# A change to a kernel

A Trainium2 kernel in Tile for eight cores. Each change is traced through the code before it is run; then its result is given, and at the end why.

## The inputs

From the reference program:

~~~python
kernel_name = 'mk_metaformer_d1_conv_nchw128_570e5f'
~~~

The reference program's inputs, by name, type and shape, before any split over the cores:

~~~text
x: bfloat16 [32, 128, 110, 110]
L0_conv_conv_w: bfloat16 [1, 128, 7, 7]
L0_conv_conv_b: bfloat16 [1]
L0_conv_bn_g: bfloat16 [1]
L0_conv_bn_b: bfloat16 [1]
L0_conv_bn_m: bfloat16 [1]
L0_conv_bn_v: bfloat16 [1]
L0_conv_w_qkv: bfloat16 [384, 128]
L0_conv_b_qkv: bfloat16 [384]
L0_conv_w_o: bfloat16 [128, 128]
L0_conv_b_o: bfloat16 [128]
L0_conv_ln1_g: bfloat16 [128]
L0_conv_ln1_b: bfloat16 [128]
L0_conv_w1: bfloat16 [256, 128]
L0_conv_b1: bfloat16 [256]
L0_conv_w2: bfloat16 [128, 256]
L0_conv_b2: bfloat16 [128]
L0_conv_ln2_g: bfloat16 [128]
L0_conv_ln2_b: bfloat16 [128]
L0_ffn_gate_w: bfloat16 [64, 128]
L0_ffn_gate_b: bfloat16 [64]
L0_ffn_weight1: bfloat16 [64, 129, 512]
L0_ffn_weight2: bfloat16 [64, 513, 128]
~~~

## The kernel

This version passes the check below. Parts that the changes do not touch are left out, as marked.

~~~python
import numpy as np
from concourse import bass, mybir
from concourse.libnrt import (
    PhysicalAddress,
    get_dma_mask_from_physical,
    logical_to_physical_core_id,
)
F32 = mybir.dt.float32
BF = mybir.dt.bfloat16
I32 = mybir.dt.int32
U32 = mybir.dt.uint32
U16 = mybir.dt.uint16
AF = mybir.ActivationFunctionType
OP = mybir.AluOpType
AX = mybir.AxisListType
GROUPS = [list(range(8))]
NR = 4
C = 128
H = 110
NPIX = H * H
K = 768
NSTEP = 11
CH = 22
T_ATT, T_DEN, T_FRO, T_TAI, T_STO, T_SET = 128.5e3, 60e3, 88e3, 70e3, 14e3, 8e3
HV = ((0, 384), (384, 768))
BIG = 30000.0
def input_shard_spec():
    ax = ("core_a", "core_b", "hbm")
    return {
        "x": (ax, None, None, None),
        "L0_ffn_weight1": (ax, None, None),
        "L0_ffn_weight2": (ax, None, None),
    }
def _positions():
    pos = np.arange(NPIX, dtype=np.float32)[:, None]
    div = np.exp(np.arange(0, C, 2, dtype=np.float32) * -(np.log(10000.0) / C)).astype(np.float32)
    pe = np.zeros((NPIX, C), dtype=np.float32)
    pe[:, 0::2] = np.sin(pos * div)
    pe[:, 1::2] = np.cos(pos * div)
    return np.ascontiguousarray(pe.reshape(H, H, C).transpose(1, 0, 2).reshape(NPIX, C))
class Kern:
    def __init__(self, tc, ins, outs):
        self.tc, self.nc, self.ins, self.out = tc, tc.nc, ins, outs[0]
    def const(self, name, arr, dt):
        nc = self.nc
        arr = np.ascontiguousarray(arr, dtype=np.float32)
        if dt == BF:
            import ml_dtypes
            arr = arr.astype(ml_dtypes.bfloat16)
        d = nc.inline_tensor(arr, name="cst_" + name)
        t = self.cp.tile(list(arr.shape), dt, name="c_" + name)
        nc.sync.dma_start(t[:], d[:])
        return t
    def setup(self):
        nc, ins = self.nc, self.ins
        cp, tp = self.cp, self.tp
        eye = np.eye(128)
        self.ident = self.const("ident", eye, BF)
        self.identf = self.const("identf", eye, F32)
        self.onesb = self.const("onesb", np.ones((128, 128)), BF)
        self.onesf = self.const("onesf", np.ones((128, 128)), F32)
        self.c110 = self.const("c110", np.full((128, 128), 110.0), BF)
        self.cmat = self.const("cmat", eye - 1.0 / 128, F32)
        self.jcol = self.const("jcol", np.full((128, 2), 1.0 / 128), BF)
        self.ltb = self.const("ltb", np.triu(np.ones((H, H)), 1), BF)
        sh = np.zeros((H, 7, H))
        for kx in range(7):
            for w in range(H):
                s = w + 5 * (kx - 3)
                if 0 <= s < H:
                    sh[s, kx, w] = 1
        self.shift = self.const("shift", sh, F32)
        self.mask16 = self.const("mask16", np.equal(np.arange(128)[:, None] % 16, np.arange(16)[None]), F32)
        offs = np.array([[32.0 / 4 ** (it + 1) * j for j in (1, 2, 3)] for it in range(NSTEP)]).reshape(-1)
        self.offs = self.const("offs", np.broadcast_to(offs, (128, 3 * NSTEP)), F32)
        self.iota = self.const("iota", np.broadcast_to(np.arange(K), (128, K)), F32)
        self.iop = self.const("iop", np.arange(128)[:, None], F32)
        self.pos = nc.inline_tensor(self._bf(_positions()), name="cst_pos")
        def eps(v, nm):
            t = cp.tile([128, 1], F32, name=nm)
            nc.vector.memset(t[:], v)
            return t
        self.zero = cp.tile([128, H], F32, name="zero")
        nc.vector.memset(self.zero[:], 0.0)
        self.e5 = eps(1e-5, "e5")
        self.e6 = eps(1e-6, "e6")
        sc = tp.tile([128, 5], BF, name="bnraw")
        for i, nm in enumerate(["conv_b", "bn_g", "bn_b", "bn_m", "bn_v"]):
            nc.sync.dma_start(sc[:, i:i + 1], ins["L0_conv_" + nm][:].unsqueeze(0).to_broadcast([128, 1]))
        sf = tp.tile([128, 5], F32, name="bnf")
        nc.vector.tensor_copy(sf[:], sc[:])
        self.bns = cp.tile([128, 1], F32, name="bns")
        self.bnb = cp.tile([128, 1], F32, name="bnb")
        nc.scalar.activation(self.bns[:], sf[:, 4:5], AF.Sqrt, bias=self.e5[:])
        nc.vector.reciprocal(self.bns[:], self.bns[:])
        nc.vector.tensor_mul(self.bns[:], self.bns[:], sf[:, 1:2])
        nc.vector.tensor_sub(self.bnb[:], sf[:, 0:1], sf[:, 3:4])
        nc.vector.tensor_mul(self.bnb[:], self.bnb[:], self.bns[:])
        nc.vector.tensor_add(self.bnb[:], self.bnb[:], sf[:, 2:3])
        taps = tp.tile([128, 49], BF, name="taps")
        nc.sync.dma_start(taps[:], self.ins["L0_conv_conv_w"][0].rearrange("c a b -> c (a b)"))
        gr = tp.tile([64, 128], BF, name="gr")
        nc.sync.dma_start(gr[:], self.ins["L0_ffn_gate_w"][:, :])
        cat = tp.tile([128, 113], F32, name="cat")
        ps = self.sm([128, 64], BF)
# ... lines 106 to 108 left out
        self.gtf = cp.tile([128, 64], F32, name="gtf")
        nc.vector.tensor_copy(self.gtf[:], cat[:, 49:113])
        psc = self.sm([128, 113], F32)
        nc.tensor.matmul(psc[:], self.cmat[:], cat[:], start=True, stop=True)
        hi = cp.tile([128, 113], BF, name="wchi")
        self.wlo = cp.tile([128, 113], BF, name="wclo")
        nc.vector.tensor_copy(hi[:], psc[:])
        nc.vector.tensor_sub(self.wlo[:], psc[:], hi[:])
        self.whi = hi
    def transposed(self, dst, src, m):
        nc = self.nc
        ps = self.sm([128, 128], BF)
        nc.tensor.transpose(ps[:, :src.shape[0]], src, self.ident[:src.shape[0], :src.shape[0]])
        nc.vector.tensor_copy(dst, ps[:, :m])
    def setup_rest(self):
        nc, ins = self.nc, self.ins
        cp, tp = self.cp, self.tp
        def ldrow(name, n=1):
            t = tp.tile([128, n], BF, name="lr_" + name)
            src = ins[name]
            nc.sync.dma_start(t[:], src[:].rearrange("(n p) -> p n", p=128))
            f = cp.tile([128, n], F32, name="lf_" + name)
            nc.vector.tensor_copy(f[:], t[:])
            return f
# ... lines 133 to 138 left out
        self.be2 = ldrow("L0_conv_ln2_b")
        e8 = np.zeros((64, 4, 128))
        for q in range(4):
            for p in range(128):
                e8[16 * q + p // 8, q, p] = 1
        self.e8 = self.const("e8", e8, F32)
        self.m8 = self.const("m8", np.equal(np.arange(128)[:, None] % 8, np.arange(8)[None]), F32)
        base = np.zeros((64, 11, 8))
        for hf in range(2):
            for i in range(5):
                base[:, hf * 5 + i, :] = (hf * 55 + 11 * i) * H
        base[:, 10, :] = NPIX
        self.ibase = self.const("ibase", base.reshape(64, 88), F32)
        wq = self.ins["L0_conv_w_qkv"]
        bq = self.ins["L0_conv_b_qkv"]
        self.wqk = cp.tile([128, 2, 2, 128], BF, name="wqk")
        self.bqk = cp.tile([128, 2, 2], F32, name="bqk")
        raw = tp.tile([128, 2, 2, 128], BF, name="wqkraw")
        rb = tp.tile([128, 2, 2], BF, name="bqkraw")
        nc.vector.memset(raw[:], 0.0)
        nc.vector.memset(rb[:], 0.0)
        for s in range(2):
            for g in range(2):
                for h in range(4):
                    r0 = s * 128 + (g * 4 + h) * 16
                    nc.sync.dma_start(raw[32 * h:32 * h + 16, s, g, :], wq[r0:r0 + 16, :])
                    nc.sync.dma_start(rb[32 * h:32 * h + 16, s, g:g + 1], bq[r0:r0 + 16].unsqueeze(1))
                self.transposed(self.wqk[:, s, g, :], raw[:, s, g, :], 128)
                yield 1000
        nc.vector.tensor_copy(self.bqk[:], rb[:])
        nc.vector.tensor_scalar(self.bqk[:, 0, :], self.bqk[:, 0, :], 0.25, None, OP.mult)
        kone = self.const("kone", (np.arange(128) % 32 == 16).astype(np.float32)[:, None], F32)
        for g in range(2):
            nc.vector.tensor_add(self.bqk[:, 1, g:g + 1], self.bqk[:, 1, g:g + 1], kone[:])
        wvr = tp.tile([128, 128], BF, name="wvr")
        nc.sync.dma_start(wvr[:], wq[256:384, :])
        self.wv = cp.tile([128, 8, 32], BF, name="wv")
        nc.vector.memset(self.wv[:], 0.0)
        ps = self.sm([128, 128], BF)
        nc.tensor.transpose(ps[:], wvr[:], self.ident[:])
        nc.vector.tensor_copy(self.wv[:, :, 0:16], ps[:].rearrange("p (h d) -> p h d", d=16))
        bvr = tp.tile([128, 128], BF, name="bvr")
        nc.sync.dma_start(bvr[:], bq[256:384].unsqueeze(0).to_broadcast([128, 128]))
        self.bv = cp.tile([128, 8, 32], F32, name="bv")
        nc.vector.memset(self.bv[:], 0.0)
        nc.vector.memset(self.bv[:, :, 16:17], 1.0)
        nc.vector.tensor_copy(self.bv[:, :, 0:16], bvr[:].rearrange("p (h d) -> p h d", d=16))
        wor = tp.tile([128, 128], BF, name="wor")
        nc.sync.dma_start(wor[:], self.ins["L0_conv_w_o"][:, :])
        wop = tp.tile([128, 8, 32], BF, name="wop")
        nc.vector.memset(wop[:], 0.0)
        nc.vector.tensor_copy(wop[:, :, 0:16], wor[:].rearrange("p (h d) -> p h d", d=16))
        self.wo = cp.tile([128, 2, 128], BF, name="wo")
# ... lines 192 to 194 left out
        w1r = tp.tile([128, 2, 128], BF, name="w1r")
        nc.sync.dma_start(w1r[:], self.ins["L0_conv_w1"][:, :].rearrange("(n p) c -> p n c", p=128))
        self.w1 = cp.tile([128, 2, 128], BF, name="w1")
        w2r = tp.tile([128, 256], BF, name="w2r")
        nc.sync.dma_start(w2r[:], self.ins["L0_conv_w2"][:, :])
        self.w2 = cp.tile([128, 2, 128], BF, name="w2")
        for n in range(2):
            self.transposed(self.w1[:, n, :], w1r[:, n, :], 128)
            self.transposed(self.w2[:, n, :], w2r[:, n * 128:(n + 1) * 128], 128)
        w1e, w2e = self.ins["L0_ffn_weight1"], self.ins["L0_ffn_weight2"]
        yield 1000
        self.ew1 = cp.tile([128, 8, 512], BF, name="ew1")
        nc.scalar.dma_start(self.ew1[:], w1e[:, 0:128, :].rearrange("e c h -> c e h"))
        self.ew2 = cp.tile([128, 8, 4, 128], BF, name="ew2")
        for e in range(8):
            nc.scalar.dma_start(self.ew2[:, e], w2e[e, 0:512, :].rearrange("(m p) o -> p m o", p=128))
        yield 2000
        eb = tp.tile([128, 5, 8], BF, name="eb")
        ebr = tp.tile([8, 640], BF, name="ebr")
        nc.scalar.dma_start(ebr[:, 0:512], w1e[:, 128, :])
        nc.scalar.dma_start(ebr[:, 512:640], w2e[:, 512, :])
        for m in range(5):
            self.transposed(eb[:, m, :], ebr[:, m * 128:(m + 1) * 128], 8)
        self.eb1 = cp.tile([128, 8, 4], F32, name="eb1")
        nc.vector.tensor_copy(self.eb1[:], eb[:, 0:4, :].rearrange("p m e -> p e m"))
        self.eb2 = cp.tile([128, 8], F32, name="eb2")
        nc.vector.tensor_copy(self.eb2[:], eb[:, 4, :])
        p = np.arange(128)[:, None, None]
        q = np.arange(4)[None, :, None]
        self.msel = self.const("msel", np.arange(64)[None, None, :] == 16 * q + p // 8, F32)
        self.mneg = cp.tile([128, 6, 8, 32], BF, name="mneg")
        nc.vector.memset(self.mneg[:], 0.0)
        yield 100
    def _bf(self, a):
        import ml_dtypes
        return a.astype(ml_dtypes.bfloat16)
    def sm(self, shape, dt):
        return self.pss.tile(shape, dt, name="sm", tag="sm")
    def sp(self, n=512):
        return self.psx.tile([128, n], F32, name="sp", tag="sp")
    def rsqrt(self, out, v, eps, pool, shape):
        nc = self.nc
        w = pool.tile(shape, F32, name="rq_w")
        t = pool.tile(shape, F32, name="rq_t")
        g = pool.tile(shape, I32, name="rq_g")
        nc.vector.tensor_scalar(w[:], v, eps, None, OP.add)
        nc.vector.tensor_scalar(g[:], w[:].bitcast(I32), 1, None, OP.logical_shift_right)
        nc.vector.tensor_scalar(out[:].bitcast(I32), g[:], -1, 0x5F3759DF, OP.mult, OP.add)
        for _ in range(4):
            nc.vector.scalar_tensor_tensor(t[:], out[:], -0.5, out[:], OP.mult, OP.mult)
            nc.vector.tensor_tensor(t[:], t[:], w[:], OP.mult)
            nc.vector.scalar_tensor_tensor(out[:], t[:], 1.5, out[:], OP.add, OP.mult)
    def dense_ln(self, t, sink):
        nc, tk, wk = self.nc, self.tk, self.wk
        self.cen = cen = tk.tile([128, K], F32, name="cen")
        sq = tk.tile([128, K], BF, name="sq")
        for a, b in HV:
            cps = self.sp(384)
            nc.tensor.matmul(cps[:], self.cmat[:], t[:, a:b], start=True, stop=True)
            nc.scalar.activation(sq[:, a:b], cps[:], AF.Square)
            nc.scalar.activation(cen[:, a:b], cps[:], AF.Copy)
            yield 1000
        vc = self.sp(6)
        for q in range(6):
            nc.tensor.matmul(vc[:, q:q + 1], sq[:, q * 128:(q + 1) * 128], self.jcol[:, 0:1], start=True, stop=True)
        rs = wk.tile([128, 6], F32, name="rs6")
        self.rsqrt(rs, vc[:], 1e-5, wk, [128, 6])
        hi = wk.tile([128, 2, 6], BF, name="rs6b")
# ... lines 263 to 265 left out
        for a, b in HV:
            ps = self.sp(384)
            for q in range(a // 128, b // 128):
                for n in range(2):
                    nc.tensor.matmul(ps[:, q * 128 - a:q * 128 - a + 128], hi[:, n, q:q + 1].to_broadcast([128, 128]), self.ident[:], start=n == 0, stop=n == 1)
            nc.vector.tensor_tensor(cen[:, a:b], cen[:, a:b], ps[:], OP.mult)
            sink(slice(a, b))
            yield 1000
    def front(self, i):
        nc, wk, st = self.nc, self.wk, self.st[i]
        xc = self.xp.tile([128, NPIX], BF, name="xc")
        st["xc"] = xc
        src = self.ins["x"][i].rearrange("c h w -> c (h w)")
        for a in range(5):
            s = slice(a * CH * H, (a + 1) * CH * H)
            nc.sync.dma_start(xc[:, s], src[:, s])
        yield 100
        bst = self.yk.tile([H, H, 6], F32, name="bst", tag="oh")
        held = []
        for g in range(23):
            if g < 22:
                ps = self.sm([H, 5, 128], BF)
                for k in range(5):
                    h = g * 5 + k
                    nc.tensor.transpose(ps[:, k, :], xc[:, h * H:(h + 1) * H], self.ident[:])
                held.append(ps)
            if g:
                ps = held.pop(0)
# ... lines 294 to 296 left out
        v = wk.tile([H, H], F32, name="v_wh")
        r = wk.tile([H, H], F32, name="r_wh")
        nmr = wk.tile([H, H], F32, name="nmr_wh")
        m = wk.tile([H, H], F32, name="t1_wh")
        t = wk.tile([H, H], F32, name="t2_wh")
# ... lines 302 to 306 left out
        nc.vector.tensor_scalar(v[:], v[:], 1.0 / 128, None, OP.mult)
        nc.scalar.activation(t[:], v[:], AF.Sqrt, bias=self.e6[:H])
        nc.vector.reciprocal(r[:], t[:])
        nc.vector.scalar_tensor_tensor(nmr[:], m[:], -0.5, r[:], OP.mult, OP.mult)
        yield 1500
        z = self.zp.tile([H, H, 49], F32, name="z", tag="z")
        for g in range(11):
# ... lines 314 to 321 left out
            nc.scalar.activation(z[:, hs, :], ps[:], AF.Copy)
            nc.gpsimd.tensor_tensor(z[:, hs, :], z[:, hs, :], r[:, hs].unsqueeze(2).to_broadcast([H, 10, 49]), OP.mult)
            yield 500
        ps = self.sm([H, H], F32)
        order = [(3, kx) for kx in range(7)] + [(ky, kx) for ky in (0, 1, 2, 4, 5, 6) for kx in range(7)]
        for n, (ky, kx) in enumerate(order):
            d = 5 * (ky - 3)
            a, b = max(0, -d), min(H, H - d)
            nc.tensor.matmul(ps[:, a:b], self.shift[:, kx, :], z[:, a + d:b + d, ky * 7 + kx], start=n == 0, stop=n == 48)
            if n % 7 == 6:
                yield 1300
        st["conv"] = True
        key = wk.tile([H, H], F32, name="key")
        imp = wk.tile([H, H], F32, name="imp")
        nc.scalar.activation(key[:], ps[:], AF.Gelu, bias=self.bnb[:H], scale=self.bns[:H])
        nc.scalar.activation(imp[:], key[:], AF.Exp, scale=-1.0)
        nc.vector.tensor_scalar(imp[:], imp[:], 1.0, None, OP.add)
        nc.vector.reciprocal(imp[:], imp[:])
        nc.vector.tensor_scalar(key[:], key[:], 17.33, None, OP.min)
        a = wk.tile([H, H], F32, name="a_wh")
        b = self.cy.tile([H, H], F32, name="b_wh")
        a1 = self.cy.tile([H, H], F32, name="a1_wh")
        t = wk.tile([H, H], F32, name="t2_wh")
        s = wk.tile([H, H], F32, name="s_wh")
        kT, aT, bT = (wk.tile([H, H], F32, name=nm) for nm in ("kT", "aT", "bT"))
        def tr(dst, src):
            pt = self.sm([H, H], F32)
            nc.tensor.transpose(pt[:], src[:], self.identf[:H, :H])
            nc.scalar.activation(dst[:], pt[:], AF.Copy)
        tr(kT, key)
# ... lines 352 to 356 left out
        nc.vector.tensor_mul(t[:], t[:], v[:])
        nc.scalar.activation(t[:], t[:], AF.Sqrt, bias=self.e5[:H])
        nc.vector.reciprocal(t[:], t[:])
        nc.vector.tensor_mul(s[:], a1[:], t[:])
        nc.sync.dma_start(st["sdr"][:].rearrange("o (w h) -> (o w) h", h=H), s[:])
        st["a1"], st["b"] = a1, b
        tr(aT, a)
        tr(bT, b)
        yield 1500
        yield from self.select(i, kT)
        yield from self.compact(i, aT, bT)
    def select(self, i, key):
        nc, wk, st = self.nc, self.wk, self.st[i]
        w = 32.0
        lo = wk.tile([128, 1], F32, name="lo")
        th = wk.tile([128, 3], F32, name="th")
        junk = wk.tile([H, H], F32, name="t1_wh")
        nc.vector.memset(lo[:], -0.25)
        for it in range(NSTEP):
            w = w / 4
            nc.vector.tensor_scalar(th[:], self.offs[:, 3 * it:3 * it + 3], lo[:], None, OP.add)
            cnt = wk.tile([H, 3], F32, name="cnt", bufs=2)
            for j in range(3):
                nc.vector.tensor_scalar(junk[:], key[:], th[:H, j:j + 1], None, OP.is_ge, OP.add, accum_out=cnt[:, j:j + 1])
            cb = wk.tile([H, 3], BF, name="cntb", bufs=2)
            nc.vector.tensor_copy(cb[:], cnt[:])
            ps = self.sm([128, 3], F32)
            nc.tensor.matmul(ps[:], self.onesb[:H, :], cb[:], start=True, stop=True)
            yield 1100
            j3 = wk.tile([128, 3], F32, name="j3")
            sc = wk.tile([128, 1], F32, name="sc")
            nc.vector.tensor_scalar(j3[:], ps[:], K - 0.5, None, OP.is_ge, OP.add, accum_out=sc[:])
            nc.vector.scalar_tensor_tensor(lo[:], sc[:], w, lo[:], OP.mult, OP.add)
        hi = wk.tile([128, 1], F32, name="bhi")
        nc.vector.tensor_scalar(hi[:], lo[:], w, None, OP.add)
        mh = wk.tile([H, H], F32, name="mh", tag="key")
        tie = wk.tile([H, H], F32, name="tie", tag="imp")
        cnt = wk.tile([H, 1], F32, name="cnt1")
        cb = wk.tile([H, 2], BF, name="cb2")
        trow = wk.tile([H, H], F32, name="trow", tag="nmr_wh")
        nc.vector.tensor_scalar(mh[:], key[:], hi[:H], None, OP.is_ge, OP.add, accum_out=cnt[:])
        nc.vector.scalar_tensor_tensor(tie[:], key[:], lo[:H], mh[:], OP.is_ge, OP.subtract)
        nc.vector.tensor_copy(cb[:, 0:1], cnt[:])
        nc.vector.tensor_tensor_scan(trow[:], tie[:], self.zero[:H, 0:H], 0.0, OP.add, OP.add)
        nc.vector.tensor_copy(cb[:, 1:2], trow[:, H - 1:H])
        ps = self.sm([128, 2], F32)
        nc.tensor.matmul(ps[:, 0:1], self.onesb[:H, :], cb[:, 0:1], start=True, stop=True)
        nc.tensor.matmul(ps[:H, 1:2], self.ltb[:], cb[:, 1:2], start=True, stop=True)
        yield 1200
        need = wk.tile([128, 1], F32, name="need")
        nc.vector.tensor_scalar(need[:], ps[:, 0:1], -1.0, float(K), OP.mult, OP.add)
        lim = wk.tile([H, 1], F32, name="lim")
        nc.vector.tensor_sub(lim[:], need[:H], ps[:H, 1:2])
        sel = wk.tile([H, H], F32, name="sel", tag="v_wh")
        nc.vector.scalar_tensor_tensor(sel[:], trow[:], lim[:], tie[:], OP.is_le, OP.mult)
        nc.vector.tensor_add(sel[:], mh[:], sel[:])
        rk = wk.tile([H, H], F32, name="rk", tag="a_wh")
        nc.vector.tensor_tensor_scan(rk[:], sel[:], self.zero[:H, 0:H], 0.0, OP.add, OP.add)
        rc = wk.tile([H, 1], BF, name="rc")
        nc.vector.tensor_copy(rc[:], rk[:, H - 1:H])
        ps = self.sm([H, 1], F32)
        nc.tensor.matmul(ps[:], self.ltb[:], rc[:], start=True, stop=True)
        pt = self.sm([H, H], F32)
        nc.tensor.transpose(pt[:], sel[:], self.identf[:H, :H])
        yield 1200
        ce = wk.tile([H, 1], F32, name="ce")
        ci = wk.tile([H, 1], F32, name="ci")
# ... lines 424 to 426 left out
        mask = self.cy.tile([H, H], BF, name="mask")
# ... lines 428 to 431 left out
    def compact(self, i, aT, bT):
        nc, wk, yk, cy, st = self.nc, self.wk, self.yk, self.cy, self.st[i]
        rk, ce, ci, xc = st["rk"], st["ce"], st["ci"], st["xc"]
        A = yk.tile([H, K], BF, name="A")
        D = yk.tile([H, K], BF, name="D")
        oh = yk.tile([H, K], F32, name="oh")
        inn = yk.tile([H, K], BF, name="inn")
        nc.vector.tensor_scalar(A[:], self.iota[:H], ci[:], None, OP.is_ge)
        nc.vector.scalar_tensor_tensor(oh[:], self.iota[:H], ce[:], A[:], OP.is_ge, OP.subtract)
        yield 1500
        for a, b in HV:
            G = self.sm([H, 384], F32)
            nc.tensor.matmul(G[:], rk[:], oh[:, a:b], start=True, stop=True)
            nc.vector.tensor_tensor(D[:, a:b], G[:], self.iota[:H, a:b], OP.is_le)
        yield 1000
        wi = wk.tile([128, 48], F32, name="wi")
        for a, b in HV:
            ps = self.sm([128, 384], F32)
            nc.tensor.matmul(ps[:], self.c110[:H, :], A[:, a:b], start=True, stop=False)
            nc.tensor.matmul(ps[:], self.onesb[:H, :], D[:, a:b], start=False, stop=True)
            w16 = yk.tile([128, 24, 16], F32, name="w16")
            nc.vector.tensor_tensor(w16[:], ps[:].rearrange("p (s q) -> p s q", q=16), self.mask16[:].unsqueeze(1).to_broadcast([128, 24, 16]), OP.mult)
            nc.vector.tensor_reduce(wi[:, a // 16:b // 16], w16[:], AX.X, OP.add)
            yield 1000
        idx16 = wk.tile([128, 48], U16, name="idx16")
        nc.vector.tensor_copy(idx16[:], wi[:])
        xg = cy.tile([128, K, 1], BF, name="xg")
        pj = self.sm([128, 6], F32)
        for q in range(6):
            s = slice(q * 128, (q + 1) * 128)
            nc.tensor.matmul(pj[:, q:q + 1], A[:, s], self.onesb[:H, 0:1], start=True, stop=False)
            nc.tensor.matmul(pj[:, q:q + 1], D[:, s], self.c110[:H, 0:1], start=False, stop=True)
        rowj = self.cy3.tile([128, 6], I32, name="rowj")
        nc.vector.tensor_copy(rowj[:], pj[:])
        pg = yk.tile([128, 6, 128], BF, name="pg")
        for q in range(6):
            nc.gpsimd.indirect_dma_start(
                out=pg[:, q, :], out_offset=None, in_=self.pos[:, :],
                in_offset=bass.IndirectOffsetOnAxis(ap=rowj[:, q:q + 1], axis=0))
        yield 1000
        nc.gpsimd.indirect_copy(xg[:], xc[:], idx16[:], i_know_this_is_slow=True)
        yield 8000
        for a, b in HV:
            col = self.sm([H, 384], F32)
            nc.tensor.matmul(col[:], self.onesb[:H, :H], D[:, a:b], start=True, stop=True)
            nc.vector.tensor_scalar(inn[:, a:b], col[:], self.iop[:H], None, OP.is_equal)
        yield 1000
        tok = cy.tile([128, K], F32, name="tok")
        tokb = cy.tile([128, K], BF, name="tokb")
        for a, b in HV:
            pr = []
            for nm, src in (("pra", aT), ("prb", bT)):
                ps = self.sm([H, 384], F32)
                nc.tensor.matmul(ps[:], src[:], oh[:, a:b], start=True, stop=True)
                p = yk.tile([H, 384], F32, name=nm)
# ... lines 487 to 501 left out
    def dense(self, i):
# ... lines 503 to 505 left out
        cand = self.cy.tile([128, 40], F32, name="cand")
        cix = self.cy.tile([128, 40], U32, name="cix")
        ssum = self.cy.tile([128, 5], F32, name="ssum")
        st["cand"], st["cix"], st["ssum"] = cand, cix, ssum
        def rows(ch):
            xs = self.rp.tile([H, 11, 128], BF, name="xs", tag="rows")
# ... lines 512 to 525 left out
        def expo(sb, n):
            nc.scalar.activation(sb[:], sb[:], AF.Exp, bias=neg[:, n:n + 1], accum_out=ssum[:, n:n + 1])
# ... lines 528 to 548 left out
        neg = self.wk.tile([128, 5], F32, name="neg")
        def scales(n):
            sb = self.lp.tile([128, 1210], F32, name="sb")
            for hf in range(2):
                o = (hf * 55 + 11 * n) * H
                nc.sync.dma_start(sb[64 * hf:64 * hf + 64, :], sdr[:, o:o + 1210].to_broadcast([64, 1210]))
            return sb
# ... lines 556 to 568 left out
    def attend(self, i):
        nc, wk, tk, st = self.nc, self.wk, self.tk, self.st[i]
        tok, tokb, xg = st["tok"], st["tokb"], st["xg"]
        q1 = [tk.tile([128, K], BF, name="q1", tag="q", bufs=2) for _ in range(2)]
        kk = tk.tile([128, 2, K], BF, name="kk")
# ... lines 574 to 580 left out
        va = tk.tile([128, 6, 8, 32], BF, name="va")
        mx = wk.tile([128, 8, 6], F32, name="mx")
        mxc = wk.tile([128, 8, 6], F32, name="mxc")
        q2 = [None, None]
        at = tk.tile([128, 2, K], BF, name="at")
        def values():
            for kc in range(0, 6, 2):
                ps = self.sp(512)
                for j in range(2):
                    nc.tensor.matmul(ps[:, j * 256:(j + 1) * 256], tokb[:, (kc + j) * 128:(kc + j + 1) * 128], self.wv[:].rearrange("p a b -> p (a b)"), start=True, stop=True)
                nc.vector.tensor_tensor(va[:, kc:kc + 2].rearrange("p k a b -> p k (a b)"), ps[:].rearrange("p (k f) -> p k f", k=2), self.bv[:].rearrange("p a b -> p (a b)").unsqueeze(1).to_broadcast([128, 2, 256]), OP.add)
                yield 700
        def scores(lhs, rhs, h, use, cost):
            for c in range(0, 6, 2):
                for n in range(3):
                    def make(c=c, n=n):
                        ps = self.psx.tile([128, 2, 512], F32, name="sp", tag="sp")
                        for j in range(2 if n == 0 else 1):
                            for e in range(2):
                                hr = slice(32 * (h + e), 32 * (h + e) + 32)
                                r0 = (c + j if n == 0 else c + n - 1) * 128
                                dst = ps[:, e, j * 256:j * 256 + 256] if n == 0 else ps[:, e, :]
                                nc.tensor.matmul(dst, lhs[hr, r0:r0 + 128], rhs[hr, 512:768] if n == 0 else rhs[hr, 0:512], start=True, stop=True)
                        return ps
                    yield make, (lambda ps, c=c, n=n: use(ps, c, n)), cost
        def stream(items):
            wait = []
            for make, use, cost in items:
                wait.append((make(), use, cost))
                if len(wait) > 1:
                    ps, u, c = wait.pop(0)
                    u(ps)
                    yield c
            for ps, u, c in wait:
                u(ps)
                yield c
        def rowmax(g, h):
            def use(ps, c, n):
                hd = slice(4 * g + h, 4 * g + h + 2)
                if n == 0:
                    nc.vector.tensor_reduce(mxc[:, hd, c:c + 2], ps[:].rearrange("p e (a b) -> p e a b", a=2), AX.X, OP.max)
                else:
                    nc.vector.tensor_reduce(mx[:, hd, c + n - 1], ps[:], AX.X, OP.max)
            return scores(q1[g], kk[:, g], h, use, 1150)
        def shift(g):
            q2[g] = tk.tile([128, K], BF, name="q2", tag="q", bufs=2)
# ... lines 627 to 637 left out
        def weigh(g, h, acc):
            def use(ps, c, n):
                E = self.ep.tile([128, 2, 512], BF, name="E")
                nc.scalar.activation(E[:], ps[:], AF.Exp)
                for j in range(2 if n == 0 else 1):
                    for e in range(2):
                        hr = slice(32 * (h + e), 32 * (h + e) + 32)
                        if n == 0:
                            nc.tensor.matmul(acc[hr, 512:768], va[:, c + j, 4 * g + h + e, :], E[:, e, j * 256:j * 256 + 256], start=c + j == 0, stop=c + j == 5)
                        else:
                            nc.tensor.matmul(acc[hr, 0:512], va[:, c + n - 1, 4 * g + h + e, :], E[:, e, :], start=c + n == 1, stop=c + n == 6)
            return scores(kk[:, g], q2[g], h, use, 950)
        def close(g, acc):
            raw = tk.tile([128, K], F32, name="raw")
# ... lines 652 to 655 left out
            dn = wk.tile([96, 32], F32, name="dn")
            nc.sync.dma_start(dn[:], dd[0].rearrange("h (a f) -> (h a) f", f=32))
            yield 3000
            rc = wk.tile([96, 32], F32, name="rcd")
            nc.vector.reciprocal(rc[:], dn[:])
            nc.sync.dma_start(dd[1].rearrange("h (a f) -> (h a) f", f=32), rc[:])
            rec = tk.tile([128, K], F32, name="rec", tag="cen")
# ... lines 663 to 667 left out
        def chain(*its):
            for it in its:
                yield from it
        def zip2(one, two):
            for a, b in zip(one, two):
                yield a
                yield b
# ... lines 675 to 678 left out
        acc = self.psa.tile([128, K], F32, name="acc")
# ... lines 680 to 682 left out
        acc = self.psa.tile([128, K], F32, name="acc")
        yield from stream(chain(weigh(1, 0, acc), weigh(1, 2, acc)))
        yield from close(1, acc)
        t = tk.tile([128, K], F32, name="t")
        t1 = tk.tile([128, K], F32, name="t1")
        t1b = tk.tile([128, K], BF, name="t1b")
# ... lines 689 to 694 left out
        def norm1(s):
            nc.scalar.activation(t1[:, s], self.cen[:, s], AF.Identity, bias=self.be1[:], scale=self.g1[:])
            nc.gpsimd.tensor_copy(t1b[:, s], t1[:, s])
        yield from self.dense_ln(t, norm1)
        hb = tk.tile([128, 2, K], BF, name="hb", tag="va")
# ... lines 700 to 709 left out
        x1 = tk.tile([128, K], F32, name="x1", tag="t1")
        x1b = tk.tile([128, K], BF, name="x1b", tag="t1b")
        def norm2(s):
            t2 = self.cen[:, s]
            nc.scalar.activation(t2, t2, AF.Identity, bias=self.be2[:], scale=self.g2[:])
            nc.vector.tensor_tensor(x1[:, s], t2, xg[:, s, 0], OP.add)
            nc.gpsimd.tensor_copy(x1b[:, s], x1[:, s])
        yield from self.dense_ln(t, norm2)
        er = tk.tile([128, 6, 128], BF, name="er", tag="at")
        for q0 in (0, 3):
            ps = self.psx.tile([128, 3, 128], BF, name="spb", tag="sp")
# ... lines 721 to 724 left out
        lt = tk.tile([64, K], F32, name="lt", tag="raw")
        def norm3(s):
            ps = self.sp(384)
            nc.tensor.matmul(ps[:64], self.gtf[:], self.cen[:, s], start=True, stop=True)
            nc.scalar.activation(lt[:, s], ps[:64], AF.Copy)
        yield from self.dense_ln(x1, norm3)
        mt = self.cy.tile([64, 8], F32, name="mt")
        it = self.cy.tile([64, 8], U32, name="it")
        et = self.cy.tile([64, 1], F32, name="et")
        nc.vector.max(mt[:], lt[:])
        nc.vector.max_index(it[:], mt[:], lt[:])
        neg = wk.tile([64, 1], F32, name="neg2")
# ... lines 737 to 740 left out
    def tail(self, i):
        nc, wk, zk, st = self.nc, self.wk, self.zk, self.st[i]
        cand, cix, ssum, scr, rowj = st["cand"], st["cix"], st["ssum"], st["scr"], st["rowj"]
        M = zk.tile([64, 88], F32, name="M")
        I = zk.tile([64, 88], F32, name="I")
        ss = zk.tile([64, 11], F32, name="ss")
# ... lines 747 to 752 left out
        top = zk.tile([64, 8], F32, name="top")
        pos = zk.tile([64, 8], U32, name="posu")
        nc.vector.max(top[:], M[:])
        nc.vector.max_index(pos[:], top[:], M[:])
        posf = zk.tile([64, 8], F32, name="posf")
        nc.vector.tensor_copy(posf[:], pos[:])
        gm = zk.tile([64, 1], F32, name="gm")
        nc.vector.tensor_scalar(gm[:], top[:, 0:1], -1.0, None, OP.mult)
        em = zk.tile([64, 11], F32, name="em")
        nc.scalar.activation(em[:], M[:].rearrange("p (a b) -> p a b", b=8)[:, :, 0], AF.Exp, bias=gm[:])
        it = zk.tile([64, 2, 8], F32, name="itv")
        nc.scalar.activation(it[:, 1, :], top[:], AF.Exp, bias=gm[:])
        oh = zk.tile([64, 8, 88], F32, name="oh88", tag="big2")
# ... lines 766 to 769 left out
        Z = zk.tile([64, 1], F32, name="Z")
# ... lines 771 to 774 left out
        ps = self.sm([128, 4, 16], F32)
        for q in range(4):
            nc.tensor.matmul(ps[:, q, :], self.e8[:, q, :], it[:].rearrange("p a b -> p (a b)"), start=True, stop=True)
        pk = zk.tile([128, 8, 8], F32, name="pk")
        nc.vector.tensor_tensor(pk[:], ps[:].rearrange("p q (a b) -> p (q a) b", b=8), self.m8[:].unsqueeze(1).to_broadcast([128, 8, 8]), OP.mult)
        both = zk.tile([128, 4, 2], F32, name="both")
        nc.vector.tensor_reduce(both[:].rearrange("p q a -> p (q a)"), pk[:], AX.X, OP.add)
        ii = zk.tile([128, 4], I32, name="ii")
        nc.vector.tensor_copy(ii[:], both[:, :, 0])
        rows = zk.tile([128, 4, 128], BF, name="rows")
# ... lines 785 to 789 left out
        dg = zk.tile([64, 64, 8], F32, name="dg", tag="big2")
        nc.vector.tensor_tensor(dg[:], it[:, 0:1, :].to_broadcast([64, 64, 8]), self.identf[:64, 0:64].unsqueeze(2).to_broadcast([64, 64, 8]), OP.mult)
        ps = self.sm([128, 512], F32)
        nc.tensor.matmul(ps[:], self.onesf[:64, :], dg[:].rearrange("p a b -> p (a b)"), start=True, stop=True)
        irow = zk.tile([128, 512], F32, name="irow", tag="big2")
        nc.scalar.activation(irow[:], ps[:], AF.Copy)
        wsel = zk.tile([128, 4, 64], BF, name="wsel")
        nc.vector.tensor_tensor(wsel[:], self.msel[:], both[:, :, 1:2].to_broadcast([128, 4, 64]), OP.mult)
        yield 1500
        bs = zk.tile([128, 4, 6], F32, name="st2")
        mv = zk.tile([128, 4, 2], F32, name="mv")
        rs = zk.tile([128, 4], F32, name="rs4")
        u = zk.tile([128, 4, 128], BF, name="u4")
# ... lines 803 to 811 left out
        pool = zk.tile([128, 8, 8], BF, name="poolT")
        nc.vector.tensor_copy(pool[:].rearrange("p a b -> p (a b)"), pp[:])
        recv = zk.tile([128, 8, 8], BF, name="recv1")
# ... lines 815 to 820 left out
        for q in range(4):
            mm = zk.tile([128, 512], BF, name="mm", bufs=2)
            nc.vector.tensor_scalar(mm[:], irow[:], both[:, q, 0:1], None, OP.is_equal)
            nc.tensor.matmul(ap[:], wsel[:, q, :], mm[:], start=q == 0, stop=q == 3)
        Ab = zk.tile([64, 512], BF, name="Ab")
# ... lines 826 to 828 left out
        for e in range(8):
            for m in range(4):
                nc.tensor.matmul(hp[:, e, m, :], self.ew1[:, e, m * 128:(m + 1) * 128], recv[:, :, e], start=True, stop=True)
        hs = zk.tile([128, 8, 4, 8], F32, name="hs")
        nc.vector.tensor_tensor(hs[:], hp[:], self.eb1[:].unsqueeze(3).to_broadcast([128, 8, 4, 8]), OP.add)
        hb = zk.tile([128, 8, 4, 8], BF, name="hsb")
        nc.scalar.activation(hb[:], hs[:], AF.Gelu)
        yield 3000
        op = self.sm([128, 8, 8], F32)
        for e in range(8):
            for m in range(4):
                nc.tensor.matmul(op[:, e, :], self.ew2[:, e, m, :], hb[:, e, m, :], start=m == 0, stop=m == 3)
        ob = zk.tile([128, 8, 8], BF, name="ob")
        nc.vector.tensor_tensor(ob[:].rearrange("p s e -> p e s"), op[:], self.eb2[:].unsqueeze(2).to_broadcast([128, 8, 8]), OP.add)
        back = zk.tile([128, 8, 8], BF, name="recv2")
        yield 2500
# ... lines 845 to 850 left out
        oe = zk.tile([64, 128], BF, name="oe")
        nc.vector.tensor_copy(oe[:], bp[:])
        tp = self.sm([128, 4, 128], F32)
        for q in range(4):
            nc.tensor.matmul(tp[:, q, :], Ab[:, q * 128:(q + 1) * 128], oe[:], start=True, stop=True)
        new = zk.tile([128, 4, 128], BF, name="new")
        nc.vector.tensor_tensor(new[:], tp[:], rows[:], OP.add)
        for q in range(4):
            nc.gpsimd.indirect_dma_start(
# ... lines 860 to 862 left out
        er = zk.tile([128, 6, 128], BF, name="er2")
        nc.sync.dma_start(er[:], scr[NPIX:NPIX + K, :].rearrange("(q p) c -> p q c", p=128))
        yield 2500
        for q in range(6):
# ... lines 867 to 871 left out
        fin = self.zp.tile([128, NPIX], BF, name="fin", tag="z")
# ... lines 873 to 875 left out
        def read(ch):
            rbs[ch] = self.rp.tile([H, 11, 128], BF, name="rb", tag="rows")
            nc.sync.dma_start(rbs[ch][:], view[:, ch * 11:ch * 11 + 11, :])
        read(0)
        for ch in range(10):
# ... lines 881 to 889 left out
            yield 1400
        yield from self.ship(i, fin, st["dbuf"])
    def ship(self, i, fin, dbuf):
        nc, tc = self.nc, self.tc
        ov = self.out[:, :, :, :].rearrange("b c h w -> b c (h w)")
        with tc.collective(replica_groups=GROUPS, shared_outs=[dbuf[:]], sems=2) as cc:
            recv = cc.sems[0]
            for arm in tc.SwitchCoreId([mybir.EngineType.Pool, mybir.EngineType.SP], n=256):
                lg = arm.logical
                rank = lg % 8
                if rank:
                    node = arm.node_id_4 & 1
                    src = logical_to_physical_core_id(lg % 128, node, trn_type="TRN2")
                    dst = logical_to_physical_core_id(lg % 128 - rank, node, trn_type="TRN2")
                    pa = PhysicalAddress.from_phys(dst)
                    cc.remote_dma(dbuf[rank], fin[:], remote_sem=recv, pid=pa.pnc, routing_id=pa.rid,
                                  dma_engine_mask=get_dma_mask_from_physical(src, dst))
                else:
                    cc.wait_entry_barrier(synchronizes=[dbuf[:]])
                    nc.sync.dma_start(ov[i], fin[:])
            yield 12000
            for arm in tc.SwitchCoreId([mybir.EngineType.Pool], n=256):
                if arm.logical % 8 == 0:
                    tot = 0
                    for k in range(1, 8):
                        tot += 16 if k < 4 else 8
                    cc.wait_inc(recv, tot, acquire=[dbuf[:]])
            inc = cc.remote_sem_update_broadcast(cc.sems[1], replica_group_size=8, release=[fin[:]]).ins.remote_sem_inc()
            yield 3000
            cc.wait_inc(cc.sems[1], inc, acquire=[fin[:]])
        yield 1000
    def stores(self, i):
        nc, tc, dbuf = self.nc, self.tc, self.st[i]["dbuf"]
        ov = self.out[:, :, :, :].rearrange("b c h w -> b c (h w)")
        for k in range(1, 8):
            for p in (0, 64):
                for arm in tc.SwitchCoreId([mybir.EngineType.SP], n=256):
                    if arm.logical % 8 == 0:
                        nc.sync.dma_start(ov[k * 4 + i, p:p + 64], dbuf[k, p:p + 64])
                yield 1000
    def weave(self, *threads):
        live = [[0.0, total, n, g] for n, (total, g) in enumerate(threads)]
        while live:
            live.sort(key=lambda e: (e[0] / e[1], e[2]))
            for e in live:
                try:
                    c = next(e[3])
                except StopIteration:
                    self.spent[e[3].__name__] = e[0]
                    live.remove(e)
                    break
                if c is not None:
                    e[0] += c
                    break
    def run(self):
        from contextlib import ExitStack
        tc = self.tc
        self.st = [dict() for _ in range(NR)]
        self.spent = {}
        with ExitStack() as es:
            pool = lambda n, b: es.enter_context(tc.tile_pool(name=n, bufs=b))
            self.cp = pool("const", 1)
            self.pss = es.enter_context(tc.tile_pool(name="pss", bufs=2, space=bass.MemoryType.PSUM))
            self.psx = es.enter_context(tc.tile_pool(name="psx", bufs=2, space=bass.MemoryType.PSUM))
            self.psa = es.enter_context(tc.tile_pool(name="psa", bufs=1, space=bass.MemoryType.PSUM))
            self.xp = pool("xp", 2)
# ... lines 956 to 960 left out
            dp = es.enter_context(tc.tile_pool(name="dp", bufs=2, space=bass.MemoryType.DRAM))
            for i in range(NR):
                self.st[i]["scr"] = dp.tile([NPIX + K, C], BF, name="scr%d" % i, bufs=1)
                self.st[i]["sdr"] = dp.tile([1, NPIX], F32, name="sdr%d" % i, bufs=1)
                self.st[i]["den"] = [dp.tile([2, 4, K], F32, name="den%d_%d" % (i, g), bufs=1) for g in range(2)]
                self.st[i]["dbuf"] = dp.tile([8, 128, NPIX], BF, name="dbuf%d" % i, bufs=1)
            with tc.tile_pool(name="tmp", bufs=1) as self.tp:
                f0 = self.front(0)
                next(f0)
                self.setup()
                self.weave((T_FRO, f0), (T_SET, self.setup_rest()))
            self.zk = pool("zk", 1)
            self.rp = pool("rp", 3)
            self.tk = pool("tk", 1)
            self.ep = pool("ep", 2)
            self.lp = pool("lp", 2)
            for i in range(NR):
                th = [(T_ATT, self.attend(i)), (T_DEN, self.dense(i))]
                if i + 1 < NR:
                    th.insert(0, (T_FRO, self.front(i + 1)))
                if i:
                    th.append((T_TAI, self.tail(i - 1)))
                if i > 1:
                    th.append((T_STO, self.stores(i - 2)))
                self.weave(*th)
            th = [(T_TAI, self.tail(NR - 1))]
            if NR > 1:
                th.append((T_STO, self.stores(NR - 2)))
            self.weave(*th)
            self.weave((T_STO, self.stores(NR - 1)))
def kernel(tc, ins, outs):
    Kern(tc, ins, outs).run()
~~~

## The check

Each version is built for the chip and then run in the instruction-level simulator with its race detector on. The run must end, and the outputs must be finite and agree with the reference within bounds. A version can fail by a data race, a semaphore race, a deadlock, NaN or inf, wrong values, a read of memory that it has not written, or a refusal by the build. The simulator fills memory that was never written with NaN and refuses most reads of bytes that still belong to an earlier tile. Tile gives a tile its slot at its first write; tiles of one tag take their slots in the order in which the code first writes them, while other ready work may be reordered; a deadlock over slots is found when the kernel is built.

## Change 1, to the kernel above

~~~diff
--- before.py
+++ after.py
@@ -21,7 +21,7 @@
 K = 768
 NSTEP = 11
 CH = 22
-T_ATT, T_DEN, T_FRO, T_TAI, T_STO, T_SET = 128.5e3, 60e3, 88e3, 70e3, 14e3, 8e3
+T_ATT, T_DEN, T_FRO, T_TAI, T_STO, T_SET = 128.5e3, 60e3, 88e3, 70e3, 14e3, 50e3
 HV = ((0, 384), (384, 768))
 BIG = 30000.0
 def input_shard_spec():
@@ -56,47 +56,15 @@
         cp, tp = self.cp, self.tp
         eye = np.eye(128)
         self.ident = self.const("ident", eye, BF)
-        self.identf = self.const("identf", eye, F32)
-        self.onesb = self.const("onesb", np.ones((128, 128)), BF)
-        self.onesf = self.const("onesf", np.ones((128, 128)), F32)
-        self.c110 = self.const("c110", np.full((128, 128), 110.0), BF)
-        self.cmat = self.const("cmat", eye - 1.0 / 128, F32)
-        self.jcol = self.const("jcol", np.full((128, 2), 1.0 / 128), BF)
-        self.ltb = self.const("ltb", np.triu(np.ones((H, H)), 1), BF)
-        sh = np.zeros((H, 7, H))
-        for kx in range(7):
-            for w in range(H):
-                s = w + 5 * (kx - 3)
-                if 0 <= s < H:
-                    sh[s, kx, w] = 1
-        self.shift = self.const("shift", sh, F32)
-        self.mask16 = self.const("mask16", np.equal(np.arange(128)[:, None] % 16, np.arange(16)[None]), F32)
-        offs = np.array([[32.0 / 4 ** (it + 1) * j for j in (1, 2, 3)] for it in range(NSTEP)]).reshape(-1)
-        self.offs = self.const("offs", np.broadcast_to(offs, (128, 3 * NSTEP)), F32)
-        self.iota = self.const("iota", np.broadcast_to(np.arange(K), (128, K)), F32)
-        self.iop = self.const("iop", np.arange(128)[:, None], F32)
-        self.pos = nc.inline_tensor(self._bf(_positions()), name="cst_pos")
         def eps(v, nm):
             t = cp.tile([128, 1], F32, name=nm)
             nc.vector.memset(t[:], v)
             return t
-        self.zero = cp.tile([128, H], F32, name="zero")
-        nc.vector.memset(self.zero[:], 0.0)
         self.e5 = eps(1e-5, "e5")
         self.e6 = eps(1e-6, "e6")
-        sc = tp.tile([128, 5], BF, name="bnraw")
-        for i, nm in enumerate(["conv_b", "bn_g", "bn_b", "bn_m", "bn_v"]):
-            nc.sync.dma_start(sc[:, i:i + 1], ins["L0_conv_" + nm][:].unsqueeze(0).to_broadcast([128, 1]))
-        sf = tp.tile([128, 5], F32, name="bnf")
-        nc.vector.tensor_copy(sf[:], sc[:])
-        self.bns = cp.tile([128, 1], F32, name="bns")
-        self.bnb = cp.tile([128, 1], F32, name="bnb")
-        nc.scalar.activation(self.bns[:], sf[:, 4:5], AF.Sqrt, bias=self.e5[:])
-        nc.vector.reciprocal(self.bns[:], self.bns[:])
-        nc.vector.tensor_mul(self.bns[:], self.bns[:], sf[:, 1:2])
-        nc.vector.tensor_sub(self.bnb[:], sf[:, 0:1], sf[:, 3:4])
-        nc.vector.tensor_mul(self.bnb[:], self.bnb[:], self.bns[:])
-        nc.vector.tensor_add(self.bnb[:], self.bnb[:], sf[:, 2:3])
+        yield 0
+        self.identf = self.const("identf", eye, F32)
+        self.cmat = self.const("cmat", eye - 1.0 / 128, F32)
         taps = tp.tile([128, 49], BF, name="taps")
         nc.sync.dma_start(taps[:], self.ins["L0_conv_conv_w"][0].rearrange("c a b -> c (a b)"))
         gr = tp.tile([64, 128], BF, name="gr")
@@ -115,6 +83,43 @@
         nc.vector.tensor_copy(hi[:], psc[:])
         nc.vector.tensor_sub(self.wlo[:], psc[:], hi[:])
         self.whi = hi
+        yield 100
+        self.onesb = self.const("onesb", np.ones((128, 128)), BF)
+        self.onesf = self.const("onesf", np.ones((128, 128)), F32)
+        self.c110 = self.const("c110", np.full((128, 128), 110.0), BF)
+        self.jcol = self.const("jcol", np.full((128, 2), 1.0 / 128), BF)
+        self.ltb = self.const("ltb", np.triu(np.ones((H, H)), 1), BF)
+        sh = np.zeros((H, 7, H))
+        for kx in range(7):
+            for w in range(H):
+                s = w + 5 * (kx - 3)
+                if 0 <= s < H:
+                    sh[s, kx, w] = 1
+        yield 100
+        self.shift = self.const("shift", sh, F32)
+        self.mask16 = self.const("mask16", np.equal(np.arange(128)[:, None] % 16, np.arange(16)[None]), F32)
+        offs = np.array([[32.0 / 4 ** (it + 1) * j for j in (1, 2, 3)] for it in range(NSTEP)]).reshape(-1)
+        self.offs = self.const("offs", np.broadcast_to(offs, (128, 3 * NSTEP)), F32)
+        self.iota = self.const("iota", np.broadcast_to(np.arange(K), (128, K)), F32)
+        self.iop = self.const("iop", np.arange(128)[:, None], F32)
+        self.pos = nc.inline_tensor(self._bf(_positions()), name="cst_pos")
+        self.zero = cp.tile([128, H], F32, name="zero")
+        nc.vector.memset(self.zero[:], 0.0)
+        sc = tp.tile([128, 5], BF, name="bnraw")
+        for i, nm in enumerate(["conv_b", "bn_g", "bn_b", "bn_m", "bn_v"]):
+            nc.sync.dma_start(sc[:, i:i + 1], ins["L0_conv_" + nm][:].unsqueeze(0).to_broadcast([128, 1]))
+        sf = tp.tile([128, 5], F32, name="bnf")
+        nc.vector.tensor_copy(sf[:], sc[:])
+        self.bns = cp.tile([128, 1], F32, name="bns")
+        self.bnb = cp.tile([128, 1], F32, name="bnb")
+        nc.scalar.activation(self.bns[:], sf[:, 4:5], AF.Sqrt, bias=self.e5[:])
+        nc.vector.reciprocal(self.bns[:], self.bns[:])
+        nc.vector.tensor_mul(self.bns[:], self.bns[:], sf[:, 1:2])
+        nc.vector.tensor_sub(self.bnb[:], sf[:, 0:1], sf[:, 3:4])
+        nc.vector.tensor_mul(self.bnb[:], self.bnb[:], self.bns[:])
+        nc.vector.tensor_add(self.bnb[:], self.bnb[:], sf[:, 2:3])
+        yield 1000
+        yield from self.setup_rest()
     def transposed(self, dst, src, m):
         nc = self.nc
         ps = self.sm([128, 128], BF)
@@ -204,10 +209,13 @@
         w1e, w2e = self.ins["L0_ffn_weight1"], self.ins["L0_ffn_weight2"]
         yield 1000
         self.ew1 = cp.tile([128, 8, 512], BF, name="ew1")
-        nc.scalar.dma_start(self.ew1[:], w1e[:, 0:128, :].rearrange("e c h -> c e h"))
+        heavy = []
+        self.heavy = heavy
+        d = nc.sync.dma_start(self.ew1[:], w1e[:, 0:128, :].rearrange("e c h -> c e h"))
         self.ew2 = cp.tile([128, 8, 4, 128], BF, name="ew2")
+        heavy.append(d)
         for e in range(8):
-            nc.scalar.dma_start(self.ew2[:, e], w2e[e, 0:512, :].rearrange("(m p) o -> p m o", p=128))
+            heavy.append(nc.sync.dma_start(self.ew2[:, e], w2e[e, 0:512, :].rearrange("(m p) o -> p m o", p=128)))
         yield 2000
         eb = tp.tile([128, 5, 8], BF, name="eb")
         ebr = tp.tile([8, 640], BF, name="ebr")
@@ -327,10 +335,13 @@
         for n, (ky, kx) in enumerate(order):
             d = 5 * (ky - 3)
             a, b = max(0, -d), min(H, H - d)
-            nc.tensor.matmul(ps[:, a:b], self.shift[:, kx, :], z[:, a + d:b + d, ky * 7 + kx], start=n == 0, stop=n == 48)
+            mmi = nc.tensor.matmul(ps[:, a:b], self.shift[:, kx, :], z[:, a + d:b + d, ky * 7 + kx], start=n == 0, stop=n == 48)
             if n % 7 == 6:
                 yield 1300
         st["conv"] = True
+        if i == 0:
+            for d in self.heavy:
+                self.after(d, mmi)
         key = wk.tile([H, H], F32, name="key")
         imp = wk.tile([H, H], F32, name="imp")
         nc.scalar.activation(key[:], ps[:], AF.Gelu, bias=self.bnb[:H], scale=self.bns[:H])
@@ -922,11 +933,18 @@
         nc, tc, dbuf = self.nc, self.tc, self.st[i]["dbuf"]
         ov = self.out[:, :, :, :].rearrange("b c h w -> b c (h w)")
         for k in range(1, 8):
-            for p in (0, 64):
-                for arm in tc.SwitchCoreId([mybir.EngineType.SP], n=256):
-                    if arm.logical % 8 == 0:
-                        nc.sync.dma_start(ov[k * 4 + i, p:p + 64], dbuf[k, p:p + 64])
-                yield 1000
+            for arm in tc.SwitchCoreId([mybir.EngineType.SP], n=256):
+                if arm.logical % 8 == 0:
+                    past = self.past.setdefault(arm.logical, [])
+                    for p in range(0, 128, 32):
+                        d = nc.sync.dma_start(ov[k * 4 + i, p:p + 32], dbuf[k, p:p + 32])
+                        if len(past) > 1:
+                            self.after(d, past[-2])
+                        past.append(d)
+            yield 2000
+    def after(self, one, two):
+        dep = mybir.DependencyInfo(mybir.DependencyClass.Sync, mybir.DependencyReason.DATA)
+        self.tc.add_manual_dep(one.ins, two.ins.name, dep, reason="paced")
     def weave(self, *threads):
         live = [[0.0, total, n, g] for n, (total, g) in enumerate(threads)]
         while live:
@@ -946,6 +964,7 @@
         tc = self.tc
         self.st = [dict() for _ in range(NR)]
         self.spent = {}
+        self.past = {}
         with ExitStack() as es:
             pool = lambda n, b: es.enter_context(tc.tile_pool(name=n, bufs=b))
             self.cp = pool("const", 1)
@@ -967,8 +986,9 @@
             with tc.tile_pool(name="tmp", bufs=1) as self.tp:
                 f0 = self.front(0)
                 next(f0)
-                self.setup()
-                self.weave((T_FRO, f0), (T_SET, self.setup_rest()))
+                rest = self.setup()
+                next(rest)
+                self.weave((T_FRO, f0), (T_SET, rest))
             self.zk = pool("zk", 1)
             self.rp = pool("rp", 3)
             self.tk = pool("tk", 1)
~~~

### Trace

1. Hunks, in diff order.
 - `T_SET` goes from 8e3 to 50e3; it is a weight in `weave` only.
 - `setup` becomes a generator. `ident`, `e5`, `e6` come before `yield 0`. Then come `identf`, `cmat`, taps, gr, cat, `wchi`, `wclo`. Then come `onesb`, `onesf`, `c110`, `jcol`, `ltb`, then `shift`, `mask16`, `offs`, `iota`, `iop`, `pos`, `zero`, `bns`, `bnb`. It ends in `yield from self.setup_rest()`. It touches pools `const` and `tmp`, and tag `sm`.
 - `ew1`, `ew2` loads move from `nc.scalar` to `nc.sync` and are kept in `self.heavy`.
 - The conv matmul is kept as `mmi`; for i == 0 each heavy load gets an edge on it.
 - `stores` uses four slices of 32 partitions where there were two of 64, with an edge to the DMA two back, per `arm.logical`.
 - `after` and `self.past` are new. `run` calls `next(rest)` and weaves it.

2. Which names does `front(0)` need, and when? `next(f0)` runs only the `xc` loads to `yield 100`. `next(rest)` then sets `ident`, `e5`, `e6`. In `weave` both ratios are 0, so index 0 (`f0`) goes first. Its printed work up to the next yields uses `self.ident` and, later, `self.e6`; both exist. Lines 294-296 and 302-306 are left out.

3. When does the second piece run? As soon as `f0` has yielded a positive cost, `rest` at 0 sorts first. The latest printed point is `yield 1500` after `nmr`, giving 1500/88e3 = 0.017. `rest` then runs to 100/50e3 = 0.002, 200/50e3 = 0.004, then 1200/50e3 = 0.024. So the three pieces are traced before the z loop, whose matmuls are in left-out lines and can want `whi` and `wlo`.

4. Is `self.shift` there before the conv? It is written in the piece after the second `yield 100`, ratio 0.004. The conv starts after 1500 + 11 × 500 = 7000 at least, ratio 0.080. `bns`, `bnb`, `offs`, `onesb` for the Gelu and `select` come later still in `front`. All are set by then, and Tile orders each const DMA before its readers.

5. Does the reorder break a read inside `setup`? `cat[:, 49:113]` feeds `gtf` and `psc`, and `psc` reads `cmat`, now set two lines above the taps load. The sum for `bns` uses `self.e5`, set in the first piece. The transposes there (106 to 108 left out) can use `ident` or `identf`; both precede them. `eye` and `cp` are locals kept across yields.

6. Could `sm` (two slots) deadlock? `front` holds one unread tile in `held` across a yield. `setup` takes `ps`, which must be read into `cat` before `psc` can be computed. `psc` is read by two Vector ops with no yield between. Even if `psc` must take the slot of the held tile, that tile's reader depends only on its own transposes, not on `psc`. No ring forms. During the conv one `sm` tile is held over seven yields, and `setup_rest` takes its `sm` tiles one at a time, each read before its next yield.

7. Does `self.heavy` exist, filled, when `front(0)` reads it? The costs before it in `rest` are 1200 + 4 × 1000 (the s, g loop) + 1000 = 6200, ratio 0.124, barring yields in left-out lines. `front` reads it after 1500 + 5500 + 7 × 1300 = 16100 at least, ratio 0.183, and the group loop of `bst` only adds. The nine loads are appended with no yield between the first and the last, so the list is complete: one `ew1`, eight `ew2`. With T_SET still at 8e3, 6200/8e3 = 0.775 would have been too late; the new constant closes this.

8. Can the backward edge make a ring? The load, traced earlier, waits on `mmi` (n = 48), traced later. `mmi` needs `z`, `shift`, the earlier conv matmuls and an `sm` slot. None reads `ew1` or `ew2`; those are read in `tail` only. Each has its own tag in `const`, so no slot waits behind them. `ebr` loads stay on `nc.scalar` and do not depend on them.

9. What if the loads stood early on the SP queue and blocked it? The later SP work in that span is `msel` and, after the conv, `sdr`. `shift`, `xc` and the other const loads the conv needs are traced earlier. So even that order lets `mmi` finish. The scheduler orders by dependence, so the loads come after it anyway. Both ends lie before any `SwitchCoreId`, which first appears in `ship`.

10. Direction of `add_manual_dep(one.ins, two.ins.name, ...)`: the first instruction holds the name of the one it waits for, the reading that fits `after(d, past[-2])` with `past[-2]` traced earlier. The opposite reading would put a later store before an earlier one. The printed lines do not settle it; the helper's name and its use point to the benign one. `.ins` on a returned instruction is used by the passing `ship`.

11. `stores` slices: p = 0, 32, 64, 96, each `p:p + 32`, cover 128 rows of `dbuf[k]` and of `ov[k * 4 + i]`; k runs 1 to 7, so 28 DMAs per image. The yields are 7 × 2000 = 14e3 = `T_STO`. Both sides are DRAM, disjoint rows. The read of `dbuf` still comes after `cc.wait_inc(recv, tot, acquire=[dbuf[:]])`.

12. The edges in `stores`: for k = 1, DMA 2 waits on DMA 0 and DMA 3 on DMA 1. At k = 2, DMA 4 waits on DMA 2, in an earlier switch. `past` is keyed by `arm.logical`, so a core waits only on a DMA its own arm issued; an arm with logical % 8 != 0 has neither. The wait points backward on one queue, and a DMA's completion does not need the SP sequencer to advance. The Trainium skill's DMA page says a semaphore wait sits on the issuing sequencer before dispatch, so a completed predecessor frees it. The open point is how Tile carries a Sync edge between two conditional blocks.

13. Space: the same tiles in the same pools, and `tmp` still closes after the weave has exhausted `rest`. No new tile is added. PSUM tags are unchanged.

14. Weighing. The riskiest new access is the pair of `ew1`/`ew2` loads held behind a later matmul, closed by the fact that only `tail` reads them and Tile tracks that read. The edges across `SwitchCoreId` arms leave a smaller risk of a hang or refusal. No fault follows from the printed lines; the forecast is a pass.

Verdict before the run: it passes the check (chance of passing: 77 in 100).

### Result

The version deadlocked.

~~~text
concourse.bass_interp.DeadlockException: Deadlock detected!
Core 0, ins I-6511, BassTileSwitchBlock from kernel.py::936 deadlocked waiting for instruction I-6523, InstDMACopy from kernel.py::940 to complete in instruction I-6511
Core 0, ins I-6511, BassTileSwitchBlock from kernel.py::936 deadlocked waiting for instruction I-6567, InstDMACopy from kernel.py::940 to complete in instruction I-6511
Core 0, ins I-6511, BassTileSwitchBlock from concourse/kernels
~~~

## Trying a fix

The message, cut after its third entry begins, stops core 0 at switch block I-6511 (line 936, the `SwitchCoreId` of `stores`), which waits for DMAs I-6523 and I-6567 (line 940), by their line and numbers likely copies inside itself. The added `self.after(d, past[-2])` brings this about: from the third slice each arm puts a Sync edge on its first two DMAs, in the same block. The numbers fit a wait carried by the whole block: the block then cannot begin until its own child completes. Keying `past` by `arm.logical` does not help. A repair has to drop completion edges between arm instructions, also those reaching the previous k, and pace from outside: two 32-row slices per block, one yield each. The `heavy` edges join instructions outside any switch and stay.

~~~diff
--- before.py
+++ after.py
@@ -934,13 +934,10 @@
         ov = self.out[:, :, :, :].rearrange("b c h w -> b c (h w)")
         for k in range(1, 8):
-            for arm in tc.SwitchCoreId([mybir.EngineType.SP], n=256):
-                if arm.logical % 8 == 0:
-                    past = self.past.setdefault(arm.logical, [])
-                    for p in range(0, 128, 32):
-                        d = nc.sync.dma_start(ov[k * 4 + i, p:p + 32], dbuf[k, p:p + 32])
-                        if len(past) > 1:
-                            self.after(d, past[-2])
-                        past.append(d)
-            yield 2000
+            for half in (0, 64):
+                for arm in tc.SwitchCoreId([mybir.EngineType.SP], n=256):
+                    if arm.logical % 8 == 0:
+                        for p in (half, half + 32):
+                            nc.sync.dma_start(ov[k * 4 + i, p:p + 32], dbuf[k, p:p + 32])
+                yield 1000
     def after(self, one, two):
         dep = mybir.DependencyInfo(mybir.DependencyClass.Sync, mybir.DependencyReason.DATA)
@@ -965,5 +962,4 @@
         self.st = [dict() for _ in range(NR)]
         self.spent = {}
-        self.past = {}
         with ExitStack() as es:
             pool = lambda n, b: es.enter_context(tc.tile_pool(name=n, bufs=b))
~~~

No instruction inside an arm carries a manual edge any more, so block I-6511 has no child to wait for. Each image keeps 28 stores of 32 rows, in 14 blocks, the count of the passing kernel, and 14 × 1000 is still `T_STO`. The slices stay disjoint and their reads of `dbuf` stay tracked. The new risk is small: two DMAs in an arm. A fault hidden behind this deadlock, perhaps in the reordered setup, weighs more; a pass is likely. Chance of passing: 88 in 100.

The patched version passed the check.

The pass bears out that, without manual edges in the arms, the block no longer waits for itself, and that the `heavy` edges on `mmi` do no harm to the check; the patched version was not run on a chip. The patch cures the fault for the check, giving up the two-in-flight bound. The yields set only the order in which the threads are traced, so the patch does not "pace from outside" while the stores run. That the repair had to drop "also those reaching the previous k" is unproven: those edges point backward and close no ring alone.

## Why change 1 failed

The rule that decides the case is that Tile orders a switch as one discrete unit, so a manual edge held by an inner copy becomes a wait of the whole block. An edge whose two ends lie in one block is then a ring of one member. The rule fits the message, and the patched run bears it out. Before the change the arms of `stores` held plain copies, ordered only by what Tile tracks on `dbuf` and the output, so no block had an edge on its own copy.

On a chip. The build stops while the instructions are being ordered, so no program exists and nothing reaches a chip.

The trace in hindsight. Step 12 went wrong. It wrote "DMA 2 waits on DMA 0 and DMA 3 on DMA 1", which is the failing pair, then closed it with "The wait points backward on one queue". That treats the edge as a wait at run time on a sequencer. It assumed without checking that an edge between two copies inside a switch stays between those copies. Its "a core waits only on a DMA its own arm issued" does not help there: while the build orders the instructions, the wait belongs to the whole block, whichever arm holds the edge. Its open point named only edges "between two conditional blocks", which close no ring by themselves.

The code would have shown it: `for p in range(0, 128, 32)` stands inside `for arm in tc.SwitchCoreId(...)`, and `past[-2]` at p = 64 is the copy at p = 0 of the same block.

Step 14 ranked the `ew1`/`ew2` loads as the riskiest, yet their edges on `mmi` stayed in the patched version, which passed. It gave a smaller risk to "edges across `SwitchCoreId` arms"; the list is keyed by `arm.logical`, so the failing edge is within one arm. Its sentence "No fault follows from the printed lines" was false: the edge from p = 64 to p = 0 in one block is printed. Step 10's doubt on direction was beside the point for the stores: either direction keeps both ends in one block.

The other counts hold on a recount of the printed lines: 6200, 16100, 28 copies per image.

To carry over. When a change adds a manual Sync dependency between instructions inside a `SwitchCoreId` arm, check whether both ends fall in the same block; the block is ordered as one unit, so such an edge makes it wait for itself.
